# A change to a kernel

A Trainium2 kernel in raw Bass. Each change is traced through the code before it is run; then its result is given, and at the end why.

## The inputs

From the reference program:

~~~python
kernel_name = 'mk_sandwich_d1_jaxref_r8_119b2f'
~~~

The reference program's inputs, by name, type and shape:

~~~text
L0_attn_x_bld: float32 [4, 1024, 128]
L0_attn_Wq: float32 [128, 16, 64]
L0_attn_Wkv_down: float32 [128, 32]
L0_attn_Wk_up: float32 [32, 16, 64]
L0_attn_Wv_up: float32 [32, 16, 64]
L0_attn_Wout: float32 [16, 64, 128]
L0_ffn_ln1_g: float32 [128]
L0_ffn_ln1_b: float32 [128]
L0_ffn_Wqkv: float32 [128, 384]
L0_ffn_Wproj: float32 [128, 128]
L0_ffn_ln2_g: float32 [128]
L0_ffn_ln2_b: float32 [128]
L0_ffn_Wgate: float32 [128, 8]
L0_ffn_W1: float32 [8, 128, 512]
L0_ffn_b1: float32 [8, 512]
L0_ffn_W2: float32 [8, 512, 128]
L0_ffn_b2: float32 [8, 128]
~~~

## The kernel

This version passes the check below. Parts that the changes do not touch are left out, as marked.

~~~python
from contextlib import ExitStack
import concourse.bass as bass
from concourse import mybir
F32 = mybir.dt.float32
F32R = mybir.dt.float32r
BF16 = mybir.dt.bfloat16
U32 = mybir.dt.uint32
ALU = mybir.AluOpType
ACT = mybir.ActivationFunctionType
AX = mybir.AxisListType
P = 128
BANK = 512
BATCH, SEQ, DIM = 4, 1024, 128
TOK = BATCH * SEQ
BLOCKS = TOK // P
SB = SEQ // P
# ... lines 17 to 19 left out
GROUP = 4
# ... lines 21 to 30 left out
RING = 4
# ... lines 32 to 35 left out
    def __init__(self, sem, start=0, per=0, short=0):
        self.sem, self.start, self.per, self.short = sem, start, per, short
# ... lines 38 to 55 left out
def norm_pieces(r):
    names = [("stats", 0), ("stats", 1), ("moments", 0), ("variance", 0), SPACE, SPACE, SPACE, ("root", 0)]
    names += [("newton", j) for j in range(5)] + [("apply", 0), ("apply", 1)]
    return [name and ("norm", (*name, r)) for name in names]
def norm_steps():
    return (norm_pieces(0) + [("norm", ("x1", 0, 0))] + norm_pieces(1) + norm_pieces(2)
            + [("norm", ("gain", 0, 2)), ("norm", ("gain", 1, 2))])
def post_steps():
    steps = [("turn x", 0), SPACE, SPACE, ("project", 0), ("project", 1), SPACE]
    steps = [step and ("post", step) for step in steps]
    steps += norm_pieces(0) + [("norm", ("gain", 0, 0)), ("norm", ("gain", 1, 0))]
# ... lines 67 to 84 left out
def shares(quads, items, places, sums):
    widths = [BANK - off for _, _, off in quads]
    costs = [TILE_COST + len(heads) * (qb + 1) * P for heads, qb in items]
    work = [2 * max(2 * P, widths[n]) + (4 if sums else 2) * widths[n - 1] + PLACE_COST
            for n in range(len(quads)) for _ in range(2)]
    due, done = [], 0
    for place in range(2 * len(quads)):
        part = min(1, sum(work[:place + 1]) / sum(work[:places]))
        while done < len(items) and sum(costs[:done + 1]) <= part * sum(costs) + TILE_COST:
# ... lines 94 to 96 left out
def pass_steps(layer, first, last):
    quads = [(c, kb, off) for c in range(CHUNKS) for kb, off in key_blocks(c)]
    steps, after = [], []
# ... lines 100 to 106 left out
    def finish(g, c):
        if layer.sums:
            return [(g, "inverse", (c, m), None) for m in range(CB)] + [(g, "scale", c, None)]
# ... lines 110 to 117 left out
    def aside(many):
        for _ in range(many):
# ... lines 120 to 165 left out
    if not first:
        kinds = [(kind, what) for _, kind, what, _ in steps]
# ... lines 168 to 173 left out
class Layer:
    def __init__(self, name, scale, sums, v_width, q_dmas, sem):
        self.scale, self.sums, self.turns, self.v_width, self.q_dmas = scale, sums, not sums, v_width, q_dmas
# ... lines 177 to 179 left out
        count = [sum(tiled(kind, what) for _, kind, what, _ in pass_steps(self, first, last))
# ... lines 181 to 198 left out
        self.stack_in = [sem(f"{name}_stack_in{r}") for r in range(RING)]
        self.max_in = [sem(f"{name}_max_in{r}") for r in range(RING)]
def build(nc, t, dump=None):
    with ExitStack() as ctx:
        tensors = {}
        def sb(name, shape, dt=F32, scope=ctx):
            tensors[name] = scope.enter_context(nc.sbuf_tensor(name, shape, dt))
            return tensors[name]
        def sem(name):
            return ctx.enter_context(nc.semaphore(name))
# ... lines 209 to 218 left out
        xn = sb("xn", [P, BLOCKS, DIM])
        stats = sb("stats", [P, SB, 6])
        mean_var = sb("mean_var", [P, SB, 2])
        var_eps = sb("var_eps", [P, SB])
        root = sb("root", [P, SB])
        rstd = sb("rstd", [P, SB])
        newton = sb("newton", [P, SB])
# ... lines 226 to 228 left out
        q_stack = sb("q_stack", [P, RING, GROUP, SEQ], F32R, both)
# ... lines 230 to 235 left out
        with ExitStack() as first:
            xn_t = sb("xn_t", [P, TOK], F32, first)
            k_stack1 = sb("k_stack1", [P, RING, SEQ], F32R, first)
            v_blocks1 = sb("v_blocks1", [P, RING, SB, LATENT], F32, first)
# ... lines 240 to 254 left out
        v_blocks2 = sb("v_blocks2", [P, RING, SB, GROUP, HD2 + 1], F32, second)
# ... lines 256 to 264 left out
        k_stack2 = sb("k_stack2", [P, RING, GROUP, SEQ], F32R, second)
# ... lines 266 to 272 left out
            assert taken <= SB * (BATCH - 1) * DIM
            return room[:, taken - columns:taken]
        def routing(columns):
            return cut(columns * EXPERTS).rearrange("p (n e) -> p n e", e=EXPERTS)
        turned = cut(SEQ)
        h2_rows = cut(SB * (DIM + 1)).rearrange("p (n d) -> p n d", n=SB)
        wproj, wgate = cut(DIM), cut(EXPERTS)
        rank, first_slot, r0 = (routing(SB) for _ in range(3))
        three, picks = routing(3 * SB), routing(3 * SB)
        gates, r1, r2 = (three[:, SB * k:SB * (k + 1), :] for k in range(3))
        chosen = [routing(SB) for _ in range(TOPK)]
        mask = routing(SB + 1)
        before = routing(1)
        row_value = cut(SB)
        picked = cut(3 * TOPK * SB).rearrange("p (k v n) -> p k v n", k=TOPK, v=3)
        slot_of, put_at = (cut(TOPK * SB).rearrange("p (k n) -> p k n", k=TOPK) for _ in range(2))
        put_at = put_at.bitcast(U32)
        attn = x[:, SB * (BATCH - 1):, :]
        affine2 = affine1
        last_part = ctx.enter_context(ExitStack())
        w1 = sb("w1", [P, 2, HIDDEN], F32, last_part)
        w2 = sb("w2", [P, 2, HIDDEN // P, DIM], F32, last_part)
        b1_rows = sb("b1_rows", [EXPERTS * HIDDEN // P, P], F32, last_part)
# ... lines 296 to 301 stand in the diff
        hidden = sb("hidden", [P, 2, HIDDEN // P, BANK], F32, last_part)
        expert_out = sb("expert_out", [P, 2, SB, DIM], F32, last_part)
        fetched = sb("fetched", [P, TOPK, BLOCKS, DIM], F32, last_part)
        x1_back = sb("x1_back", [P, BLOCKS, DIM], F32, last_part)
        x1_dram = nc.dram_tensor("x1_scratch", [BATCH, SEQ, DIM], F32).ap()
        q_dram = nc.dram_tensor("q_scratch", [BATCH, 2, HEADS, HD2, SEQ], F32).ap()
        k_dram = nc.dram_tensor("k_scratch", [BATCH, 2, HEADS, HD2, SEQ], F32).ap()
        slots_in = nc.dram_tensor("slots_in", [EXPERTS * CAPACITY, DIM + 1], F32).ap()
        token_out = nc.dram_tensor("token_out", [TOPK * TOK, DIM], F32).ap()
        def tokens(dram, b):
            return dram[b].rearrange("(n p) d -> p n d", p=P)
        def blocks_of(b):
            return slice(SB * b, SB * (b + 1))
        x_in = [sem(f"x_in{b}") for b in range(BATCH)]
        w_loaded, consts, ones_rows = sem("w_loaded"), sem("consts"), sem("ones_rows")
        sp_turn = sem("sp_turn")
        dve_step, dve_turn = sem("dve_step"), sem("dve_turn")
        var_ready, root_ready, normed = sem("var_ready"), sem("root_ready"), sem("normed")
        pre_ready, pre_done, high_written = sem("pre_ready"), sem("pre_done"), sem("high_written")
        stored = sem("stored")
        a1 = Layer("a1", KDIM ** -0.5, True, LATENT, 3 * GROUP + 2, sem)
        a2 = Layer("a2", HD2 ** -0.5, False, HD2 + 1, 9, sem)
        a1.k_stack, a1.v_blocks = k_stack1, v_blocks1
        a2.k_stack, a2.v_blocks = k_stack2, v_blocks2
        FIRST_TILES, PRE_TILES = 4 + 3, 4 + 3 * BATCH
        QUADS = 12
        A1_TILES, A2_TILES = a1.all_tiles, a2.all_tiles
        mid_tiles = []
        for b in range(BATCH + 1):
            if b < BATCH:
                mid_tiles += [("h", b, 0)] + [("qkv", b, k) for k in range(4)]
            if b:
                mid_tiles += [("qk", b - 1, w) for w in range(2)]
        x1_ready, x1_stored, h_ready = sem("x1_ready"), sem("x1_stored"), sem("h_ready")
        mid_loaded = sem("mid_loaded")
        mid_ready, mid_act, mid_dve = sem("mid_ready"), sem("mid_act"), sem("mid_dve")
# ... lines 338 to 343 stand in the diff
        zeroed, ids_ready, scattered, pool_turn = sem("zeroed"), sem("ids_ready"), sem("scattered"), sem("pool_turn")
        w_in2 = [sem(f"expert_w{k}") for k in range(2)]
        e_in = [sem(f"expert_in{k}") for k in range(2)]
        e_turned, e_turned_done = sem("expert_turned"), sem("expert_turned_done")
        hid_ready, hid_done, out_ready = sem("hidden_ready"), sem("hidden_done"), sem("out_ready")
# ... lines 349 to 354 stand in the diff
        block = ctx.enter_context(nc.Block())
        def passes(eng, do):
            do(0, True, False)
            with eng.Fori(1, BATCH - 1) as i:
                do(i, False, False)
            do(BATCH - 1, False, True)
        @block.gpsimd
        def _(pool):
            pool.memset(ident[:], 0.0).then_inc(consts, 1)
            pool.memset(late_key[:], 0.0).then_inc(consts, 1)
            pool.memset(upper[:], 1.0).then_inc(consts, 1)
            pool.memset(ones[:], 1.0).then_inc(consts, 1)
            pool.iota(token_no[:], [[P, SB]], base=1, channel_multiplier=1,
                      allow_small_or_imprecise_dtypes=True).then_inc(consts, 1)
            pool.wait_ge(consts, 5)
            pool.affine_select(out=ident[:], in_=ident[:], compare_op=ALU.not_equal, fill=1.0, base=0,
                               pattern=[[-1, P]], channel_multiplier=1).then_inc(consts, 1)
            diagonal = late_key[:, SEQ - P:]
            pool.affine_select(out=diagonal, in_=diagonal, compare_op=ALU.is_ge, fill=MASKED, base=0,
                               pattern=[[-1, P]], channel_multiplier=1).then_inc(consts, 1)
            pool.affine_select(out=upper[:], in_=upper[:], compare_op=ALU.is_ge, fill=0.0,
                               base=0, pattern=[[1, P]], channel_multiplier=-1).then_inc(consts, 1)
            pool.wait_ge(consts, 8)
            pool.memset(latent[STACK:P, :].bitcast(F32), 1.0).then_inc(ones_rows, 1)
            def mask(a):
                probs_ready = Tally(a.probs_ready, 2, UNITS * GROUPS)
                def slots(i, first, last):
                    probs_ready.turn(i)
                    for g, kind, what, quad in pass_steps(a, first, last):
# ... lines 384 to 387 left out
                        (c, kb, off), _ = what
                        exps = probs_ready.next(GROUP)
                        if kb >= CB * c:
                            pool.wait_ge(a.probs_ready, exps)
                            pool.sem_inc(a.mask_turn, 1)
                            part = probs[:, GROUP * (quad % 2):GROUP * (quad % 2 + 1), off:off + P]
                            pool.affine_select(out=part, in_=part, compare_op=ALU.is_ge, fill=0.0, base=0,
                                               pattern=[[0, GROUP], [1, P]], channel_multiplier=-1).then_inc(a.masked, 1)
                passes(pool, slots)
            def scatter(k, m, b):
                if m == 0:
                    pool.wait_ge(zeroed, 16 * 9)
                    pool.wait_ge(ids_ready, TOPK * b + k + 1)
                    pool.sem_inc(pool_turn, 1)
                pool.indirect_dma_start(
                    out=slots_in, out_offset=bass.IndirectOffsetOnAxis(ap=put_at[:, k, m:m + 1], axis=0),
                    in_=h2_rows[:, m, :], in_offset=None, bounds_check=EXPERTS * CAPACITY - 1,
                    oob_is_err=False).then_inc(scattered, 16)
            mask(a1)
            pool.wait_ge(a1.tile_done, 2 + A1_TILES)
            for rows in (slice(LATENT, 2 * LATENT), slice(2 * LATENT, P)):
                pool.memset(q_stack[rows].rearrange("p r h q -> p (r h q)").bitcast(F32), 0.0).then_inc(stack_cleared, 1)
# ... lines 410 to 416 stand in the diff
                    scatter(*what[1], BATCH - 1)
            for e in range(EXPERTS):
                pool.wait_ge(out_done, e + 1)
                for m in range(SB):
                    pool.indirect_dma_start(
# ... lines 422 to 427 stand in the diff
                sp.dma_start(x[:, blocks_of(b), :], tokens(t["x"], b)).then_inc(x_in[b], 16)
                if b == 0:
                    sp.dma_start(wq_raw, t["wq"].rearrange("d h k -> d (h k)")).then_inc(w_loaded, 16)
                    sp.dma_start(wk_raw, t["wk"].rearrange("c h k -> c (h k)")).then_inc(w_loaded, 16)
                    sp.dma_start(wv_raw, t["wv"].rearrange("c h k -> c (h k)")).then_inc(w_loaded, 16)
                    sp.dma_start(wout_raw, t["wout"].rearrange("(g two) k o -> (two k) g o", two=2)).then_inc(w_loaded, 16)
                    for r in range(3):
                        sp.dma_start(down3[:, r, :], t["wdown"]).then_inc(w_loaded, 16)
            for k, name in enumerate(("ln1_g", "ln1_b")):
                sp.dma_start(affine1[:, k, :], t[name].partition_broadcast(P)).then_inc(w_loaded, 16)
            def max_rows_in(a, r):
                for part in range(2):
                    n = GROUP * SB
                    sp.dma_start(q_stack[STACK + part:STACK + part + 1, r, :, :].bitcast(F32)
                                 .rearrange("p h (n q) -> p (h n) q", q=P),
                                 max_rows[n * part:n * (part + 1), :].bitcast(F32)).then_inc(a.max_in[r], 16)
            def store_x1(b):
                sp.wait_ge(x1_ready, SB * b + SB)
                sp.sem_inc(sp_turn, 1)
                sp.dma_start(x1_dram[bass.ds(b, 1)].rearrange("one (n p) d -> p (one n) d", p=P),
                             x[:, bass.ds(b * SB, SB), :]).then_inc(x1_stored, 16)
            def slots_of(a, stack_in):
# ... lines 450 to 464 left out
                def slots(i, first, last):
                    tile_done.turn(i, first)
                    at = -1
                    for g, kind, what, _ in pass_steps(a, first, last):
# ... lines 469 to 475 left out
                        if kind == "max rows":
                            sp.wait_ge(a.tile_done, done)
                            max_rows_in(a, (g + 1) % RING)
                            if first and not a.queries:
                                zero_slots(g)
                        elif a.queries and kind == "norm" and what[0] == "x1":
# ... lines 482 to 484 left out
            def stack_in1(g, b):
                done = a1.stack_in[g]
                for j in range(GROUP):
                    rows = slice(LATENT * j, LATENT * (j + 1))
                    for part, src in enumerate((q_high, q_high, q_low)):
                        sp.dma_start(q_stack[LATENT * part:LATENT * (part + 1), g, j, :].bitcast(F32),
# ... lines 491 to 494 left out
            def stack_in2(g, b):
                done = a2.stack_in[g]
                sp.wait_ge(qk_stored, 16 * 4 * BATCH)
                heads = slice(GROUP * g, GROUP * (g + 1))
                for part in range(4):
                    rows = slice(HD2 * part, HD2 * (part + 1))
                    for stack, dram, low in ((q_stack, q_dram, part // 2), (k_stack2, k_dram, part % 2)):
# ... lines 502 to 504 left out
            def zero_slots(r):
                rows, columns = q_stack[STACK - 64:STACK, r], GROUP * SEQ
                for dram in (slots_in, token_out):
                    part = dram.rearrange("s d -> (s d)")[64 * columns * r:64 * columns * (r + 1)]
                    sp.dma_start(part.rearrange("(p f) -> p f", p=64),
                                 rows.rearrange("p h q -> p (h q)").bitcast(F32)).then_inc(zeroed, 16)
                if r == 0:
                    rest = slots_in.rearrange("s d -> (s d)")[64 * columns * RING:].rearrange("(p f) -> p f", p=64)
                    sp.dma_start(rest, rows[:, 0, 0:EXPERTS * CAPACITY // 64].bitcast(F32)).then_inc(zeroed, 16)
            def router_in():
                sp.dma_start(wproj, t["wproj"]).then_inc(late_loaded, 16)
                sp.dma_start(wgate, t["wgate"]).then_inc(late_loaded, 16)
                for k, name in enumerate(("ln2_g", "ln2_b")):
                    sp.dma_start(affine2[:, k, :], t[name].partition_broadcast(P)).then_inc(late_loaded, 16)
            sp.wait_ge(pre_done, FIRST_TILES)
            sp.wait_ge(ones_rows, 1)
            slots_of(a1, stack_in1)
            sp.wait_ge(a1.tile_done, 2 + A1_TILES)
            sp.dma_start(wqkv[:], t["wqkv"]).then_inc(mid_loaded, 16)
            for k, name in enumerate(("rope_cos", "rope_sin")):
                sp.dma_start(rope[:, k, :, :], t[name].rearrange("(n p) j -> p n j", p=P)).then_inc(mid_loaded, 16)
            store_x1(BATCH - 1)
            for b in range(BATCH):
                for w, dram in enumerate((q_dram, k_dram)):
                    sp.wait_ge(mid_dve, 2 * b + w + 1)
                    for low, src in enumerate((qk_high, qk_low)):
# ... lines 531 to 537 stand in the diff
            sp.wait_ge(zeroed, 16 * 9)
            sp.dma_start(b1_rows[:], t["b1"].rearrange("e (f p) -> (e f) p", p=P)).then_inc(b1_loaded, 16)
            def weights_in(e, k):
                sp.dma_start(w1[:, k, :], t["w1"][e]).then_inc(w_in2[k], 16)
                sp.dma_start(w2[:, k, :, :], t["w2"][e].rearrange("(f p) d -> p f d", p=P)).then_inc(w_in2[k], 16)
                sp.dma_start(b2[:, k, :], t["b2"][e].partition_broadcast(P)).then_inc(w_in2[k], 16)
            def expert_rows_in(e, k):
                sp.dma_start(expert_in[:, k, :, :],
                             slots_in[CAPACITY * e:CAPACITY * (e + 1), :].rearrange("(n p) d -> p n d", p=P)
                             ).then_inc(e_in[k], 16)
            weights_in(0, 0)
            weights_in(1, 1)
            sp.wait_ge(scattered, 16 * TOPK * BLOCKS)
            expert_rows_in(0, 0)
            expert_rows_in(1, 1)
            for b in range(BATCH):
                sp.dma_start(x1_back[:, blocks_of(b), :], tokens(x1_dram, b)).then_inc(x1_loaded, 16)
            for e in range(EXPERTS - 2):
                sp.wait_ge(out_done, e + 1)
                weights_in(e + 2, e % 2)
                expert_rows_in(e + 2, e % 2)
            for k in range(2):
                sp.wait_ge(out_stored[k], 16 * SB * EXPERTS // 2)
            for b in range(BATCH):
                for k in range(TOPK):
                    at = TOK * k + SEQ * b
                    sp.dma_start(fetched[:, k, blocks_of(b), :],
                                 token_out[at:at + SEQ, :].rearrange("(n p) d -> p n d", p=P)).then_inc(fetched_in[b], 16)
            for b in range(BATCH):
                sp.wait_ge(final_ready, SB * (b + 1))
                sp.dma_start(tokens(t["out"], b), x[:, blocks_of(b), :]).then_inc(stored, 16)
# ... lines 569 to 572 left out
        def _(act):
# ... lines 574 to 611 left out
            def exponentials(a):
# ... lines 613 to 618 left out
                def slots(i, first, last):
# ... lines 620 to 623 left out
                    for g, kind, what, quad in pass_steps(a, first, last):
                        if kind == "score":
# ... lines 626 to 630 left out
                            act.activation(probs[:, u % 8, off:], score_ps[:, u % 2, off:], ACT.Exp,
                                           scale=a.scale).then_inc(a.probs_ready, 1)
# ... lines 633 to 640 left out
                        elif kind == "norm" and what[0] == "root":
# ... lines 642 to 647 left out
            def rounded(b):
                if b:
                    act.wait_ge(qk_stored, 16 * 4 * b)
# ... lines 651 to 668 left out
                    for two in range(2):
                        last = copy(v_tokens[:, SB * b + 2 * m + two, :, 0:HD2],
                                    tile[:, two, 2 * DIM:3 * DIM].rearrange("p (h c) -> p h c", c=HD2))
                    last.then_inc(mid_act, 1)
                    if b == 0 and m % 2:
                        square_root()
                if b:
                    rounded(b - 1)
            rounded(BATCH - 1)
            exponentials(a2)
            square_root()
            gate_exp(BATCH - 1)
            act.wait_ge(b1_turned, 1)
            for e in range(EXPERTS):
                act.wait_ge(w_in2[e % 2], 48 * (e // 2 + 1))
                for c in range(2):
                    for f in range(HIDDEN // P):
                        unit = 8 * e + 4 * c + f
                        act.wait_ge(hid_ready, unit + 1)
                        if f == 0 and 2 * e + c >= 2:
                            act.wait_ge(out_ready, 2 * e + c - 1)
                        act.activation(hidden[:, c, f, :], score_ps[:, unit % 2, :], ACT.Gelu,
# ... lines 691 to 696 stand in the diff
            pe.wait_ge(w_loaded, 16 * 9)
            for g in range(8):
                last = pe.transpose(tile_ps[:, 0, P * g:P * (g + 1)], wq_raw[:, P * g:P * (g + 1)], ident[:])
            last.then_inc(pre_ready, 1)
            for w, raw in enumerate((wk_raw, wv_raw)):
                for g in range(8):
                    at = (8 * w + g) * LATENT
                    last = pe.transpose(tile_ps[:, 1, at:at + LATENT], raw[:, P * g:P * (g + 1)], ident[0:LATENT, 0:LATENT])
            last.then_inc(pre_ready, 1)
            pe.wait_ge(pre_done, 2)
            for h in range(HEADS):
                k = slice(KDIM * (h % 2), KDIM * (h % 2 + 1))
                col = BANK * (h % 2) + LATENT * (h // 2)
                last = pe.matmul(tile_ps[:, 0, col:col + LATENT], wq_t[k, h // 2, :], wkv_t[k, 0, h // 2, :],
                                 start=True, stop=True)
            last.then_inc(pre_ready, 1)
            for h in range(HEADS):
                k = slice(KDIM * (h % 2), KDIM * (h % 2 + 1))
                j, g = h % GROUP, h // GROUP
                col = BANK * (h % 2) + P * g
                last = pe.matmul(tile_ps[LATENT * j:LATENT * (j + 1), 1, col:col + P],
                                 wkv_t[k, 1, h // 2, :], wout_raw[k, h // 2, :], start=True, stop=True)
            last.then_inc(pre_ready, 1)
            def latents(b, n):
                pe.wait_ge(normed, SB * (b + 1))
                pe.wait_ge(pre_done, n - 1)
                for m in range(SB):
                    last = pe.transpose(tile_ps[:, n % 2, P * m:P * (m + 1)], xn[:, SB * b + m, :], ident[:])
# ... lines 725 to 745 left out
            def attention(a):
# ... lines 747 to 787 left out
                def values(r, c, kb, off, quad, ready):
                    r %= RING
# ... lines 790 to 833 left out
                def slots(i, first, last):
# ... lines 835 to 837 left out
                    for g, kind, what, quad in pass_steps(a, first, last):
# ... lines 839 to 841 left out
                        if g > at:
                            if not (last and g == 3):
                                pe.wait_ge(a.stack_in[(g + 1) % RING], 16 * a.q_dmas * (i + (1 if g < 3 else 2)))
# ... lines 845 to 848 left out
                        elif kind == "max":
                            max_scores((g + 1) % RING, *what)
# ... lines 851 to 892 left out
                if not a.queries:
                    for kind, what in filter(None, post_steps()):
# ... lines 895 to 974 left out
        def _(dve):
# ... lines 976 to 980 left out
            def caught():
                dve.wait_ge(dve_step, chain.base + chain.n)
            def link(ins):
                mark(ins)
                caught()
            def norm_piece(piece, j, src, out):
                half = range(CB * j, CB * (j + 1))
                if piece == "stats":
                    if j == 0:
                        dve.sem_inc(dve_turn, 1)
                    for n in half:
                        ins = dve.bn_stats(stats[:, n, :], src[:, n, :])
                    if j == 1:
                        mark(ins)
                elif piece == "moments":
                    caught()
                    dve.sem_inc(dve_turn, 1)
                    for n in range(SB):
                        ins = dve.bn_aggr(mean_var[:, n, :], stats[:, n, :])
                    mark(ins)
                elif piece == "variance":
                    caught()
                    dve.tensor_scalar(var_eps[:], mean_var[:, :, 1], EPS, None, ALU.add).then_inc(var_ready, 1)
                elif piece == "newton":
                    if j == 0:
                        dve.wait_ge(root_ready, norms.next())
                        mark(dve.reciprocal(rstd[:], root[:]))
                        return
                    caught()
                    if j == 1:
                        mark(dve.tensor_tensor(newton[:], rstd[:], rstd[:], ALU.mult))
                    elif j == 2:
                        mark(dve.tensor_tensor(newton[:], newton[:], var_eps[:], ALU.mult))
                    elif j == 3:
                        mark(dve.tensor_scalar(newton[:], newton[:], -0.5, 1.5, ALU.mult, ALU.add))
                    elif j == 4:
                        mark(dve.tensor_tensor(rstd[:], rstd[:], newton[:], ALU.mult))
                elif piece == "apply":
                    if j == 0:
                        caught()
                    for n in half:
                        ins = dve.tensor_scalar(out[:, n, :], src[:, n, :], mean_var[:, n, 0:1], rstd[:, n:n + 1],
                                                ALU.subtract, ALU.mult)
                    if j == 1:
                        mark(ins)
            def norm(src, b, out):
                for _, (piece, j, _) in filter(None, norm_pieces(0)):
                    norm_piece(piece, j, src[:, blocks_of(b), :], out[:, blocks_of(b), :])
                caught()
            def gain_piece(j, part, vectors, signal):
                caught()
                ins = dve.tensor_tensor(part, part, vectors[:, j, :].unsqueeze(1).broadcast_to([P, SB, DIM]),
                                        (ALU.mult, ALU.add)[j])
# ... lines 1034 to 1037 left out
            def mid_norm(what, b):
                piece, j, r = what
                part = bass.ds(b * SB, SB)
                if piece == "stats" and j == 0 and r == 1:
                    dve.wait_ge(x1_ready, SB * b + SB)
                if piece == "stats" and j == 0 and r == 2:
                    caught()
                if piece == "apply" and j == 0 and r == 2:
                    dve.wait_ge(x1_stored, 16 * b + 16)
                if piece == "gain":
                    gain_piece(j, x[:, part, :], affine1, h_ready)
                elif piece == "x1":
                    caught()
                    dve.tensor_tensor(x[:, part, :], x[:, part, :], xn[:, part, :], ALU.add).then_inc(x1_ready, SB)
                else:
                    norm_piece(piece, j, (xn, x, xn)[r][:, part, :], (xn, xn, x)[r][:, part, :])
            link(dve.memset(max_parts[:].rearrange("p a b -> p (a b)").bitcast(F32), 0.0))
            def first_norm(b):
                dve.wait_ge(x_in[b], 16)
                norm(x, b, xn)
# ... lines 1058 to 1074 left out
            def attention(a):
# ... lines 1076 to 1096 left out
                def max_scores(heads, qb):
# ... lines 1098 to 1100 left out
                    for at, h in enumerate(heads):
                        row = tile[:, BANK * at:BANK * at + keys]
                        ins = dve.tensor_tensor_reduce(row, row, late_key[:, SEQ - keys:], 1.0, MASKED, ALU.add, ALU.max,
                                                       max_of[:, h, qb:qb + 1])
                    ins.then_inc(a.tile_done, 1)
                def max_to_rows(last_use):
                    dve.wait_ge(a.tile_done, tile_done.base + tile_done.n)
                    flat = max_of[:].rearrange("p h n -> p (h n)")
                    dve.tensor_scalar(max_parts[:, 0, :], flat, -1.0, None, ALU.mult).then_inc(a.high_ready, 1)
                    dve.wait_ge(a.high_ready, high_ready.next())
                    dve.scalar_tensor_tensor(out=max_parts[:, 1, :], in0=flat, scalar=-1.0, in1=max_parts[:, 0, :].bitcast(F32),
                                             op0=ALU.mult, op1=ALU.subtract).then_inc(a.parts_ready, 1)
# ... lines 1113 to 1116 left out
                def inverse(c, m):
                    part = sum_inv[:, P * m:P * (m + 1)]
                    if m == 0:
                        dve.wait_ge(a.chunk_free, chunk_free.next())
                    ins = dve.reciprocal(part, part)
                    if m == CB - 1:
                        ins.then_inc(a.inverted, 1)
                def scale(g, c):
                    dve.wait_ge(a.inverted, inverted.next())
                    part = attended[:, g, BANK * c:BANK * (c + 1)]
                    dve.tensor_tensor(part, part, sum_inv[:], ALU.mult).then_inc(a.inverse_ready, 1)
                def turn(g, c):
# ... lines 1129 to 1133 left out
                    for m in range(CB):
                        ins = dve.tensor_tensor(out[:, m, :].rearrange("p (h v) -> p h v", h=GROUP), tile[:, m, :, 0:HD2],
                                                turn_inv[:, m, :, :].broadcast_to([P, GROUP, HD2]), ALU.mult)
# ... lines 1137 to 1150 left out
                def slots(i, first, last):
# ... lines 1152 to 1156 left out
                    for g, kind, what, quad in pass_steps(a, first, last):
                        if kind == "queries":
                            queries((a.stack_in[(g + 2) % RING], 16 * a.q_dmas * (i + (1 if g < 2 else 2))))
# ... lines 1160 to 1165 left out
                        elif kind == "scale":
                            scale(g % GROUPS, what)
                        elif kind == "turn":
                            turn(g % GROUPS, what)
                        elif kind == "norm" and a.queries:
# ... lines 1171 to 1173 left out
                        elif kind == "norm":
# ... lines 1175 to 1177 left out
                        elif kind == "project":
                            tile = next_tile()
                            half, back = what
                            dve.tensor_copy(xn[:, bass.ds((i + back) * SB + CB * half, CB), :],
                                            tile[:, 0:BANK].rearrange("p (n o) -> p n o", o=DIM)).then_inc(a.tile_done, 1)
                    if first and not a.queries:
# ... lines 1184 to 1187 left out
                        link(dve.memset(before, 0.0))
# ... lines 1189 to 1193 left out
                def post_norm(piece, j, _, b):
                    out = h2_rows[:, :, 0:DIM]
                    if piece == "stats" and j == 0:
                        dve.wait_ge(a.tile_done, tile_done.here())
                    if piece == "apply" and j == 0:
                        dve.wait_ge(scattered, 16 * TOPK * SB * b)
                    if piece == "gain":
                        gain_piece(j, out, affine2, h2_ready)
                    else:
                        norm_piece(piece, j, xn[:, bass.ds(b * SB, SB), :], out)
                def routing_step(name, j, b):
                    if name == "gates" and j == 0:
                        dve.wait_ge(exp_out, b + 1)
                        return dve.tensor_reduce(row_value, gates, AX.X, ALU.add)
                    caught()
                    if name == "gates":
                        if j == 1:
                            return dve.reciprocal(row_value, row_value)
                        return dve.tensor_tensor(gates, gates, wide(row_value), ALU.mult)
                    if name == "choose":
# ... lines 1214 to 1218 left out
                        if j == 2:
                            return dve.tensor_tensor(r2, r2, rank, ALU.mult)
# ... lines 1221 to 1223 left out
                    if name == "left":
                        if j == 0:
                            return dve.tensor_tensor(r1, gates, chosen[0], ALU.mult)
# ... lines 1227 to 1229 left out
                    if name == "number":
                        if j == 0:
                            return dve.tensor_scalar(r2, r1, float(CAPACITY), None, ALU.is_le)
                        return dve.tensor_tensor(r1, r1, first_slot, ALU.add)
                    if name == "place":
                        k = j // 2
                        kept = picked[:, :, 2, :]
                        if j < 2 * TOPK and j % 2 == 0:
                            of = chosen[k].unsqueeze(1).broadcast_to([P, 3, SB, EXPERTS])
                            return dve.tensor_tensor(picks.rearrange("p (v n) e -> p v n e", v=3), of,
                                                     three.rearrange("p (v n) e -> p v n e", v=3), ALU.mult)
                        if j < 2 * TOPK:
                            return dve.tensor_reduce(picked[:, k, :, :], picks.rearrange("p (v n) e -> p v n e", v=3), AX.X, ALU.add)
                        if j == 4:
                            dve.tensor_tensor(gate_of[:, :, bass.ds(b * SB, SB)], picked[:, :, 0, :], kept, ALU.mult)
                            return dve.tensor_tensor(slot_of, picked[:, :, 1, :], kept, ALU.mult)
                        if j == 5:
                            return dve.tensor_scalar(kept, kept, -float(EXPERTS * CAPACITY), float(EXPERTS * CAPACITY),
                                                     ALU.mult, ALU.add)
                        if j == 6:
                            return dve.tensor_tensor(slot_of, slot_of, kept, ALU.add)
                        return dve.tensor_copy(put_at, slot_of)
                def post(name, j, b):
# ... lines 1253 to 1256 left out
                    elif name == "project":
                        stream = xn[:, bass.ds(b * SB + CB * j, CB), :]
                        tile = tile[:, BANK * j:BANK * (j + 1)].rearrange("p (n o) -> p n o", o=DIM)
                        dve.tensor_tensor(stream, tile, stream, ALU.add).then_inc(a.tile_done, 1)
                    elif name == "logits":
                        logits = tile[:, 0:SB * EXPERTS].rearrange("p (n e) -> p n e", e=EXPERTS)
                        link(dve.tensor_reduce(row_value, logits, AX.X, ALU.max))
# ... lines 1264 to 1266 left out
                    elif name == "mask":
                        caught()
                        dve.tensor_tensor(mask[:, 0:SB, :], chosen[0], chosen[1], ALU.add).then_inc(mask_ready, 1)
                    elif name == "count":
                        counts = tile[:, 0:(SB + 1) * EXPERTS].rearrange("p (n e) -> p n e", e=EXPERTS)
                        link(dve.tensor_tensor(r1, counts[:, 0:SB, :], before.broadcast_to([P, SB, EXPERTS]), ALU.add))
                        dve.tensor_tensor(before, counts[:, SB:, :], before, ALU.add).then_inc(a.tile_done, 1)
                    elif name == "ids":
                        caught()
                        if j:
                            dve.wait_ge(scattered, 16 * SB * (TOPK * b + j))
                        ins = dve.tensor_scalar(h2_rows[:, :, DIM:DIM + 1], token_no[:].unsqueeze(2), float(TOK * j), None, ALU.add)
                        ins.then_inc(ids_ready, 1)
                        if j == TOPK - 1:
                            mark(dve.tensor_scalar(token_no[:], token_no[:], float(SEQ), None, ALU.add))
# ... lines 1282 to 1287 left out
                if not a.queries:
                    assert chain.n == POST_MARKS
                    for kind, what in filter(None, post_steps()):
                        if kind == "norm":
# ... lines 1292 to 1298 left out
            def rotate(b):
# ... lines 1300 to 1303 left out
                part_a, part_b = (rope_part[:, k, :, :].rearrange("p n (s j) -> p n s j", j=HD2 // 2) for k in range(2))
                t1, t2 = halves[0][:, :, :, 0, :], halves[0][:, :, :, 1, :]
                if b >= 2:
                    dve.wait_ge(mid_ready, mid_at("qk", b - 2, 1) + 1)
                dve.tensor_tensor(part_a, t1, cos, ALU.mult)
                link(dve.tensor_tensor(part_b, t2, sin, ALU.mult))
                link(dve.tensor_tensor(halves[1][:, :, :, 0, :], part_a, part_b, ALU.subtract))
                dve.tensor_tensor(part_a, t1, sin, ALU.mult)
                link(dve.tensor_tensor(part_b, t2, cos, ALU.mult))
                dve.tensor_tensor(halves[1][:, :, :, 1, :], part_a, part_b, ALU.add).then_inc(qk_turned, 1)
            def rest(b):
                if b:
                    dve.wait_ge(qk_stored, 16 * 4 * b)
                for w in range(2):
                    dve.wait_ge(qk_rounded, 2 * b + w + 1)
                    dve.tensor_tensor(qk_low[:, w, :], tile_ps[:, mid_at("qk", b, w) % 2, :],
                                      qk_high[:, w, :].bitcast(F32), ALU.subtract).then_inc(mid_dve, 1)
            for _, what in filter(None, norm_steps()):
                if what == ("apply", 0, 2):
                    dve.wait_ge(mid_loaded, 48)
                    rotate(0)
                mid_norm(what, BATCH - 1)
            for b in range(BATCH):
# ... lines 1327 to 1336 stand in the diff
            dve.wait_ge(b1_ready, 1)
            dve.tensor_copy(b1[:].rearrange("p e f -> p (e f)"), score_ps[:, 0, 0:EXPERTS * HIDDEN // P]).then_inc(b1_turned, 1)
            def expert_turned(e):
                dve.wait_ge(e_turned, e + 1)
                dve.tensor_copy(expert_in_t[:, e % 2, :], tile_ps[:, 0, :]).then_inc(e_turned_done, 1)
                number, past = expert_in[:, e % 2, :, DIM], sent_back[:, 0, :]
                link(dve.tensor_scalar(past, number, 0.5, float(2 * TOPK * TOK), ALU.is_lt, ALU.mult))
                link(dve.scalar_tensor_tensor(out=sent_back[:, 1, :], in0=number, scalar=-1.0, in1=past, op0=ALU.add, op1=ALU.add))
                link(dve.tensor_copy(out_at[:, e, :], sent_back[:, 1, :]))
            expert_turned(0)
            for e in range(EXPERTS):
                if e + 1 < EXPERTS:
                    if e:
                        dve.wait_ge(hid_ready, 8 * e)
                    expert_turned(e + 1)
                dve.wait_ge(out_ready, 2 * (e + 1))
                if e >= 2:
                    dve.wait_ge(out_stored[e % 2], 16 * SB * (e // 2))
# ... lines 1355 to 1361 stand in the diff
                    for n in range(SB * b, SB * (b + 1)):
# ... lines 1363 to 1371 stand in the diff
    angle = np.arange(SEQ, dtype=np.float32)[:, None] * freq
    return np.cos(angle).astype(np.float32), np.sin(angle).astype(np.float32)
_INS = {
    "x": "L0_attn_x_bld", "wq": "L0_attn_Wq", "wdown": "L0_attn_Wkv_down", "wk": "L0_attn_Wk_up",
    "wv": "L0_attn_Wv_up", "wout": "L0_attn_Wout", "ln1_g": "L0_ffn_ln1_g", "ln1_b": "L0_ffn_ln1_b",
    "wqkv": "L0_ffn_Wqkv", "wproj": "L0_ffn_Wproj", "ln2_g": "L0_ffn_ln2_g", "ln2_b": "L0_ffn_ln2_b",
    "wgate": "L0_ffn_Wgate", "w1": "L0_ffn_W1", "b1": "L0_ffn_b1", "w2": "L0_ffn_W2", "b2": "L0_ffn_b2",
}
def kernel(**inputs):
    import numpy as np
    import concourse.bacc as bacc
    from concourse.bass_utils import run_bass_kernel_spmd
    nc = bacc.Bacc("TRN2", target_bir_lowering=False, num_devices=1)
    arrays = {f"in_{k}": np.ascontiguousarray(inputs[name]) for k, name in _INS.items()}
    arrays["in_rope_cos"], arrays["in_rope_sin"] = rope_tables()
    t = {k[3:]: nc.dram_tensor(k, a.shape, F32, kind="ExternalInput").ap() for k, a in arrays.items()}
    t["out"] = nc.dram_tensor("out", [BATCH, SEQ, DIM], F32, kind="ExternalOutput").ap()
    build(nc, t)
    got = run_bass_kernel_spmd(nc, [arrays], core_ids=[0])
    return got.results[0]["out"]
~~~

## The check

Each version is built for the chip and then run in the instruction-level simulator with its race detector on. The run must end, and the outputs must be finite and agree with the reference within bounds. A version can fail by a data race, a semaphore race, a deadlock, NaN or inf, wrong values, a read of memory that it has not written, or a refusal by the build. The simulator fills memory that was never written with NaN and refuses most reads of bytes that still belong to an earlier tile. The race detector takes semaphore waits and drains, with what follows from them, as order. Queue order serves between TensorE's matmuls and transposes, except in the row-tile case below; on another engine it does not order a compute instruction's write after an earlier compute instruction's read, whatever the distance. It also counts as data races, when nothing orders them, two engines on one PSUM bank and 32-partition quadrant, reads included; two matmuls from different row tiles of one tiling mode into one bank and quadrant; and two Pool instructions in which different Q7 cores both read or both write the same 16 partitions, the cores being counted from each operand's start partition. A wait on an engine's compute instruction covers its earlier compute instructions. Most reads of SBUF or PSUM bytes last written under another tensor's name are refused, padding included.

## Change 1, to the kernel above

~~~diff
--- before.py
+++ after.py
@@ -296,6 +296,7 @@
         b1 = sb("b1", [P, EXPERTS, HIDDEN // P], F32, last_part)
         b2 = sb("b2", [P, 2, DIM], F32, last_part)
         expert_in = sb("expert_in", [P, 2, SB, DIM + 1], F32, last_part)
+        shift = sb("shift", [P, SB], F32, last_part)
         sent_back = sb("sent_back", [P, 2, SB], F32, last_part)
         out_at = sb("out_at", [P, EXPERTS, SB], U32, last_part)
         expert_in_t = sb("expert_in_t", [P, 2, CAPACITY], F32, last_part)
@@ -338,6 +339,7 @@
         qk_drained, qk_turned, qk_rounded = sem("qk_drained"), sem("qk_turned"), sem("qk_rounded")
         qk_stored = sem("qk_stored")
         cleared = sem("cleared")
+        keys_cleared = sem("keys_cleared")
         v_ones, stack_cleared = sem("v_ones"), sem("stack_cleared")
         late_loaded, b1_loaded = sem("late_loaded"), sem("b1_loaded")
         h2_ready, exp_in, exp_out, mask_ready = sem("h2_ready"), sem("exp_in"), sem("exp_out"), sem("mask_ready")
@@ -349,6 +351,7 @@
         out_done, out_stored = sem("out_done"), [sem(f"out_stored{k}") for k in range(2)]
         b1_ready, b1_turned = sem("b1_ready"), sem("b1_turned")
         fetched_in = [sem(f"fetched_in{b}") for b in range(BATCH)]
+        shift_ready, normed_last = sem("shift_ready"), sem("normed_last")
         x1_loaded, final_ready = sem("x1_loaded"), sem("final_ready")
         def mid_at(kind, b, k):
             return mid_tiles.index((kind, b, k))
@@ -410,7 +413,7 @@
             pool.wait_ge(qk_stored, 16 * 4 * BATCH)
             pool.wait_ge(stack_cleared, 2)
             for r in (2, 3):
-                pool.memset(k_stack2[:, r].rearrange("p h q -> p (h q)").bitcast(F32), 1.0).then_inc(stack_cleared, 1)
+                pool.memset(k_stack2[:, r].rearrange("p h q -> p (h q)").bitcast(F32), 1.0).then_inc(keys_cleared, 1)
             mask(a2)
             for kind, what in filter(None, post_steps()):
                 if kind == "post" and what[0] == "scatter":
@@ -422,6 +425,11 @@
                         out=token_out, out_offset=bass.IndirectOffsetOnAxis(ap=out_at[:, e, m:m + 1], axis=0),
                         in_=expert_out[:, e % 2, m, :], in_offset=None, bounds_check=TOPK * TOK - 1,
                         oob_is_err=False).then_inc(out_stored[e % 2], 16)
+            pool.wait_ge(x1_loaded, 16 * BATCH)
+            for b in range(BATCH):
+                part = blocks_of(b)
+                pool.wait_ge(normed_last, b + 1)
+                pool.tensor_tensor(x[:, part, :], x1_back[:, part, :], xn[:, part, :], ALU.add).then_inc(final_ready, SB)
         @block.sync
         def _(sp):
             for b in range(BATCH):
@@ -531,7 +539,8 @@
                         sp.dma_start(dram[b, low].rearrange("h c q -> (h c) q"),
                                      src[:, w, :].bitcast(F32)).then_inc(qk_stored, 16)
             sp.wait_ge(qk_stored, 16 * 4 * BATCH)
-            sp.wait_ge(stack_cleared, 6)
+            sp.wait_ge(stack_cleared, 2)
+            sp.wait_ge(keys_cleared, RING)
             sp.wait_ge(v_ones, 1)
             slots_of(a2, stack_in2)
             sp.wait_ge(a2.tile_done, 2 + A2_TILES)
@@ -691,6 +700,11 @@
                                        bias=b1[:, e, f:f + 1]).then_inc(hid_done, 1)
             for b in range(BATCH):
                 square_root()
+                act.wait_ge(shift_ready, b + 1)
+                for n in range(SB):
+                    row = xn[:, SB * b + n, :]
+                    last = act.activation(row, row, ACT.Identity, bias=shift[:, n:n + 1], scale=rstd[:, n:n + 1])
+                last.then_inc(normed_last, 1)
         @block.tensor
         def _(pe):
             pe.wait_ge(consts, 8)
@@ -1327,10 +1341,8 @@
                 if b + 1 < BATCH:
                     rotate(b + 1)
                 rest(b)
-            dve.wait_ge(qk_stored, 16 * 4 * BATCH)
-            dve.wait_ge(stack_cleared, 2)
             for r in (0, 1):
-                dve.memset(k_stack2[:, r].rearrange("p h q -> p (h q)").bitcast(F32), 1.0).then_inc(stack_cleared, 1)
+                dve.memset(k_stack2[:, r].rearrange("p h q -> p (h q)").bitcast(F32), 1.0).then_inc(keys_cleared, 1)
             dve.memset(value_ps[:], 0.0).then_inc(cleared, 1)
             dve.wait_ge(cleared, 1)
             attention(a2)
@@ -1355,7 +1367,6 @@
                 dve.wait_ge(w_in2[e % 2], 48 * (e // 2 + 1))
                 dve.tensor_tensor(expert_out[:, e % 2, :, :], tile_ps[:, 1, :].rearrange("p (n d) -> p n d", d=DIM),
                                   b2[:, e % 2, :].unsqueeze(1).broadcast_to([P, SB, DIM]), ALU.add).then_inc(out_done, 1)
-            dve.wait_ge(x1_loaded, 16 * BATCH)
             for b in range(BATCH):
                 dve.wait_ge(fetched_in[b], 32)
                 for k in range(TOPK):
@@ -1363,9 +1374,15 @@
                         ins = dve.scalar_tensor_tensor(out=xn[:, n, :], in0=fetched[:, k, n, :], scalar=gate_of[:, k, n:n + 1],
                                                        in1=xn[:, n, :], op0=ALU.mult, op1=ALU.add)
                     link(ins)
-                norm(xn, b, xn)
                 part = blocks_of(b)
-                dve.tensor_tensor(x[:, part, :], x1_back[:, part, :], xn[:, part, :], ALU.add).then_inc(final_ready, SB)
+                for _, (piece, j, _) in filter(None, norm_pieces(0)):
+                    if piece == "newton" and j == 0 and b:
+                        dve.wait_ge(normed_last, b)
+                    if piece != "apply":
+                        norm_piece(piece, j, xn[:, part, :], None)
+                caught()
+                link(dve.tensor_tensor(newton[:], mean_var[:, :, 0], rstd[:], ALU.mult))
+                dve.tensor_scalar(shift[:], newton[:], -1.0, None, ALU.mult).then_inc(shift_ready, 1)
 def rope_tables():
     import numpy as np
     freq = (1.0 / np.float32(10000.0) ** (np.arange(0, HD2, 2, dtype=np.float32) / np.float32(HD2))).astype(np.float32)
~~~

### Trace

1. The hunks, in order.
- `shift` [P, SB] F32 joins `last_part`, 32 bytes per partition.
- New semaphores are `keys_cleared`, `shift_ready` and `normed_last`.
- Pool's memsets of `k_stack2` slots 2 and 3 now increment `keys_cleared`.
- Pool gains the final add into `x`, with waits on `x1_loaded` and `normed_last`.
- SP waits `stack_cleared` 2 and `keys_cleared` RING instead of `stack_cleared` 6.
- ACT gains eight Identity activations per batch over `xn`.
- DVE drops its waits on `qk_stored` and `stack_cleared` before the memsets of slots 0 and 1.
- DVE drops its `x1_loaded` wait, its apply pieces and its final add, and computes `shift`.

2. Counts of the clear semaphores. `stack_cleared` gets two increments from Pool's q_stack memsets, and Pool and SP both wait for 2. `keys_cleared` gets two from Pool and two from DVE, and SP waits for RING = 4. Could DVE's unheld increments satisfy Pool's `pool.wait_ge(stack_cleared, 2)` early? They go to `keys_cleared`, which no printed line waits on below its full total, so no mixed count can pass a wait.

3. DVE's dropped waits, first for q_stack. The DVE memsets write `k_stack2[:, r]`, a different tensor from `q_stack` in the enclosing scope `both`. The old `stack_cleared` wait therefore protected the count rather than these bytes.

4. The dropped `qk_stored` wait. `k_stack2` is created in `second`, after left-out lines 256 to 264. Pool still waits for all 256 counts of `qk_stored` before touching slots 2 and 3, which suggests that the mid buffers share `k_stack2`'s bytes. What does DVE know at the memset? `rest(3)` waited `qk_stored` 192, which covers batches 0 to 2, and `qk_rounded` 8. The four stores of batch 3 may still be reading `qk_high` and `qk_low`. If those lie under slots 0 or 1, the memset races with the stores.

5. How large is that danger? One slot is 4 * 1024 * 4 = 16 KiB, so DVE's slots are the first 32 KiB and Pool's the second. `qk_high` and `qk_low` are each indexed [P, 2, SEQ], 8 KiB apiece. With 256 q and k columns, one set of rows `halves[k]` is 8 * 256 * 4 = 8 KiB. `if b >= 2: dve.wait_ge(mid_ready, mid_at("qk", b - 2, 1) + 1)` suggests two turned sets, so 16 KiB, plus at least 8 KiB drained. `rope_part` is 2 * 8 * 128 * 4 = 8 KiB, `wqkv` 1.5 KiB and the rope tables about 0.25 KiB. That is about 33.75 KiB before the high and low parts, if these are declared in the order of use. Then the high and low parts start past 32 KiB, under Pool's slots. The declarations are left out, so this stays an estimate and not a proof.

6. The other mid buffers under slots 0 and 1. The last op of `rotate(3)` reads `part_a` and `part_b` and increments `qk_turned`. If PE waits on that, transposes, and ACT rounds the result, then DVE's wait `qk_rounded` 8 is after all of them, PE's reads of the turned rows and of `wqkv` included. The PE and ACT waits are left out, but the data can only flow that way. The loads of `wqkv` and rope are covered by `dve.wait_ge(mid_loaded, 48)`. `value_ps` is not a mid tile in any printed line.

7. `cleared`: `dve.wait_ge(cleared, 1)` follows the last memset and covers the two before it. SP's DMAs into `k_stack2` wait `keys_cleared` 4, so all the ones land first.

8. The tail on DVE, b = 0. The accumulation ends in `link(ins)`. Stats are marked and caught before moments, moments before variance, and `var_ready` wakes ACT's square root. The four Newton steps run, `caught()` waits for `rstd`, and `link` covers `newton = mean * rstd`. `shift = -newton` then increments `shift_ready`. ACT computes rstd * x - mean * rstd, which equals the former subtract and multiply up to rounding.

9. Reuse at b = 1 and b = 3. Does DVE overwrite `rstd` or `shift` while ACT reads them? `dve.wait_ge(normed_last, b)` stands before the reciprocal that writes `rstd`, and every later write of `newton` and `shift` follows it. `normed_last` sits on the eighth activation and so covers the other seven. `mean_var` is rewritten by moments, and its last reader was linked. `newton`'s unmarked reader carries `shift_ready`, which ACT awaits before `normed_last`. `var_eps` and `root` are covered by `root_ready` and the caught reciprocal.

10. Deadlock? ACT runs root b, waits `shift_ready` b+1, normalises, then root b+1. DVE at b+1 issues variance without ACT's help and waits `normed_last` b, which ACT reaches before root b+1. No cycle forms. Pool waits only on these and on `x1_loaded`, which SP loads before its `out_done` loop.

11. ACT's in-place rows. DVE's bn_stats reads of `xn` are completed through `caught()` before `shift_ready`. DVE then works on block range b+1, disjoint from ACT's. Identity takes [P, 1] scale and bias, which the Trainium skill's ScalarE page allows as per-partition pointers.

12. Pool's add. All three operands are SBUF fp32 on 128 partitions, and PSUM is not touched. Its write into `x` overlays routing scratch. DVE's reads of it precede `shift_ready`, and SP's wait on all of `scattered` precedes `expert_rows_in`, which feeds the experts, so the scatters have finished. `x1_loaded` reaches 64 = 16 * 4. `final_ready` gets 8 per batch, matching `SB * (b + 1)`. SP sends `x` only after that.

13. `shift` bytes: DVE writes all 128 by 8 elements before ACT reads them. The buffers after it, which are used only after attention, move 32 bytes, and growth is small.

14. Weighing. The tail is ordered at every reuse. The riskiest access is DVE's memset of slots 0 and 1 with batch 3's stores in flight. No printed line closes it. The size estimate of step 5 puts the stored parts under Pool's slots, whose wait `pool.wait_ge(qk_stored, 16 * 4 * BATCH)` is kept. The forecast is a pass, with a data race there as the main alternative.

Verdict before the run: it passes the check (chance of passing: 62 in 100).

### Result

The version passed the check.

## Why change 1 passed

A near version failed with a semaphore race:

~~~text
SemaphoreRace: Pool (I-433) waits for semaphore $172 stack_cleared >= 2, which can be met by Pool (I-429) (incremented it to 1), Pool (I-430) (incremented it to 2) and also by DVE (I-17401) (incremented it to 3), DVE (I-17402) (incremented it to 4): on hardware the wait may pass after either.
~~~

From that version to this one:

~~~diff
--- before.py
+++ after.py
@@ -340,4 +340,5 @@
         qk_stored = sem("qk_stored")
         cleared = sem("cleared")
+        keys_cleared = sem("keys_cleared")
         v_ones, stack_cleared = sem("v_ones"), sem("stack_cleared")
         late_loaded, b1_loaded = sem("late_loaded"), sem("b1_loaded")
@@ -413,5 +414,5 @@
             pool.wait_ge(stack_cleared, 2)
             for r in (2, 3):
-                pool.memset(k_stack2[:, r].rearrange("p h q -> p (h q)").bitcast(F32), 1.0).then_inc(stack_cleared, 1)
+                pool.memset(k_stack2[:, r].rearrange("p h q -> p (h q)").bitcast(F32), 1.0).then_inc(keys_cleared, 1)
             mask(a2)
             for kind, what in filter(None, post_steps()):
@@ -539,5 +540,6 @@
                                      src[:, w, :].bitcast(F32)).then_inc(qk_stored, 16)
             sp.wait_ge(qk_stored, 16 * 4 * BATCH)
-            sp.wait_ge(stack_cleared, 6)
+            sp.wait_ge(stack_cleared, 2)
+            sp.wait_ge(keys_cleared, RING)
             sp.wait_ge(v_ones, 1)
             slots_of(a2, stack_in2)
@@ -1341,5 +1343,5 @@
                 rest(b)
             for r in (0, 1):
-                dve.memset(k_stack2[:, r].rearrange("p h q -> p (h q)").bitcast(F32), 1.0).then_inc(stack_cleared, 1)
+                dve.memset(k_stack2[:, r].rearrange("p h q -> p (h q)").bitcast(F32), 1.0).then_inc(keys_cleared, 1)
             dve.memset(value_ps[:], 0.0).then_inc(cleared, 1)
             dve.wait_ge(cleared, 1)
~~~

The place where it could most easily have broken is the count on the clear semaphores. Change 1 removes DVE's `dve.wait_ge(stack_cleared, 2)` before its two key memsets. In the kernel before, that wait kept DVE's increments after Pool's two on `q_stack`, so Pool's `pool.wait_ge(stack_cleared, 2)` could only be met by Pool's own.

The near version's message names exactly this: the wait for 2 can be met by Pool I-429 and I-430, "and also by DVE (I-17401) ... DVE (I-17402)". Its differing lines put all key memsets on `stack_cleared`. Here they end in `.then_inc(keys_cleared, 1)`, so `stack_cleared` has only Pool's two increments. SP waits 2 there and `sp.wait_ge(keys_cleared, RING)`, the full total of 2 + 2, before it fills the stacks. The rule, a wait must not be satisfiable by an increment that it did not count and that is ordered neither after the wait nor after the increments that it counted, fits the message.

The dropped `qk_stored` wait drew no data-race report. The likely reason is that batch 3's stored buffers do not lie under slots 0 and 1; the declarations are not printed.

In the tail, `dve.wait_ge(normed_last, b)` stands before `rstd` and then `shift` are rewritten, and `shift_ready` orders ACT after DVE.

The trace in hindsight. Step 2 decided it: DVE's increments moved to a semaphore that is awaited only at its full total. Step 10 is off by one: it has DVE at b+1 wait `normed_last` b, but `dve.wait_ge(normed_last, b)` waits there for b+1. Its conclusion stands, because ACT brings the count to b+1 before root b+1. Step 9 credits `var_eps` to `root_ready` and the reciprocal, but the Newton step that multiplies by `var_eps[:]` reads it after them; that read is marked and caught by the next step, so the reuse is still ordered. Recounted: `keys_cleared` 2 + 2 = RING; slots of 4 * 1024 * 4 = 16 KiB; `qk_stored` 256 for Pool against 192 last awaited by DVE; `normed_last` and `shift_ready` 1 per batch.

Steps 4 and 5 rested on left-out declarations, and step 5's placement is an estimate that it marks as one. Step 6 rested on left-out PE and ACT waits. The pass settles the doubt of step 14 for the simulator: no reported race between DVE's memsets and batch 3's stores. Where the buffers lie remains unprinted, and the chip was not run.

To carry over. When a wait before an increment is removed, list every wait on that semaphore and check that no partial count can now be met by the freed increments. Check separately which bytes the removed wait guarded.
